# A change to a kernel

A Trainium2 kernel in Tile for eight cores. Each change is traced through the code before it is run; then its result is given, and at the end why.

## The inputs

From the reference program:

~~~python
kernel_name = 'mk_adj_preln_d4_adj_128_3b6f30'
~~~

The reference program's inputs, by name, type and shape, before any split over the cores:

~~~text
x: bfloat16 [32, 512, 128]
adj: bfloat16 [512, 512]
L0_gnn_W: bfloat16 [128, 128]
L0_gnn_b: bfloat16 [128]
L1_gnn_w3_w: bfloat16 [128, 256]
L1_gnn_w3_b: bfloat16 [128]
L1_gnn_u3_w: bfloat16 [128, 128]
L1_gnn_u3_b: bfloat16 [128]
L1_gnn_w4_w: bfloat16 [128, 256]
L1_gnn_w4_b: bfloat16 [128]
L1_gnn_w5_w: bfloat16 [128, 256]
L1_gnn_w5_b: bfloat16 [128]
L1_gnn_u5_w: bfloat16 [128, 128]
L1_gnn_u5_b: bfloat16 [128]
L2_gnn_W: bfloat16 [128, 128]
L2_gnn_a_src: bfloat16 [128, 1]
L2_gnn_a_dst: bfloat16 [128, 1]
L3_gnn_w: bfloat16 [128, 128]
L3_gnn_a_src: bfloat16 [128]
L3_gnn_a_dst: bfloat16 [128]
~~~

## The kernel

This version passes the check below.

~~~python
from contextlib import ExitStack
from concourse import mybir
from concourse.masks import make_identity
BF = mybir.dt.bfloat16
F32 = mybir.dt.float32
ALU = mybir.AluOpType
AF = mybir.ActivationFunctionType
NB, T, D, N = 4, 4, 128, 512
STEPS = 5
INF = float("inf")
DMA_X1 = True
DMA_HT = True
DMA_X2 = True
DMA_X3 = set()
L1BN = {0, 1, 2, 3}
FOLD_R = False
PRI = [[100 * b + 10 * k for k in range(9)] for b in range(NB)]
SHARED = dict(m=4, tr=4, r=4, rh=4, tz=4, z=4, hv=4, d=4, zd=4, v=3, e=3, em=3, el=3, hhT=4, xT=4, sq=4, bb=4, h0=4, ag=4, x0T=4, P=3, R=6)
def input_shard_spec():
    return {"x": (("core_a", "core_b", "hbm"), None, None)}
class Bank:
    def __init__(self):
        self.uses = 0
        self.left = 0
        self.idx = None
        self.tile = None
class Op:
    __slots__ = ("opts", "deps", "alloc", "uses", "prio", "name", "finish", "eng", "fn", "start", "idx")
ENG = {"P": "PE", "A": "A", "V": "V", "G": "G", "Q": "Q"}
PLAN = """
0G 1G 64V 237V 65V 410V 13P 2A 17P 3V 4A 5V 15P 66V 14V 18A 11P 67G 6V 16A 411V 12A 238V 7G 68V 412V 583V 69A 51P 47P 413G 41P 239V 23V 39P 49P 43P
25V 45P 24V 26V 57P 240G 8V 21A 19V 414V 48A 40V 42A 9P 20V 50A 22V 46A 415V 52A 53P 70P 10A 44A 241V 584V 416P 242A 71V 585V 54V 72P 586G 417V 58V
243P 73A 33V 587V 27V 34G 588A 30V 74Q 75V 418P 35G 244V 59P 55P 76V 419A 245P 56V 77V 421V 420Q 78G 589P 246A 60V 422V 247Q 61G 79V 248V 80A 62P 423V
590V 424G 249V 591P 31V 81Q 425V 250V 32V 82P 251G 426V 592A 593Q 83A 252V 594V 428P 427Q 253A 28V 595V 29G 84P 36V 85P 596V 63V 86P 597G 37V 87A 254Q
255P 429A 89V 38G 90V 88P 598V 256A 430P 599V 91P 92A 431P 432P 94A 257P 93G 258P 600Q 433A 259P 95V 601P 260A 96V 435V 97V 434P 436V 602A 98Q 261P
262V 437P 438A 263V 603P 604P 440A 439G 264P 605P 265A 441V 267A 442V 266G 99P 443V 606A 268V 444Q 101P 608V 269V 100A 607P 609V 270V 611A 102P 103P
104A 271Q 610P 612V 613A 105P 106V 445P 107V 109A 614V 615V 447P 110V 446A 108P 616G 272P 111A 112V 448P 617Q 273V 449P 113G 450A 274P 275P 452V 451P
277A 276P 453V 114V 455A 454P 279V 278P 115Q 280V 457A 618P 456V 282A 458V 281P 459V 619A 283G 620P 460V 284A 621P 461Q 116P 623A 285G 625V 118P 117A
626V 622P 286V 624P 627P 287V 628A 119P 120P 288Q 462P 121A 629G 630A 123V 124V 122P 463A 464P 631V 125P 126A 632V 465P 466P 128A 633V 289P 127V 634Q
467A 129V 130V 291P 290A 468P 469V 131V 472A 292P 470V 132Q 293P 294A 471P 473V 635P 474A 296V 297V 475V 295P 298P 636V 476V 299A 637P 133P 301A 300G
477V 302V 135P 478Q 134A 638P 303V 639P 640A 136P 304V 137P 138A 305Q 641P 642V 643V 645A 139P 140V 644P 141V 143A 479P 646V 647A 144V 481P 480A 648V
142P 306P 649V 145A 650V 146V 482P 651Q 307A 483P 147V 308P 484A 148V 309P 310P 149Q 311A 485P 486V 487V 489A 312P 313V 488P 314V 316A 652P 490G 491A
317V 315P 492V 653A 150P 493V 318A 494V 152P 319V 151A 495Q 654P 655P 320V 656P 657A 153P 321V 154P 155A 322Q 658P 659V 660V 662A 156P 157V 661P 158V
160A 496P 663V 664A 161V 159P 497A 665V 498P 323P 666V 162A 667V 163V 499P 668Q 324A 500P 164V 325P 501A 165V 326P 327P 166Q 328A 168P 503V 504V 502P
169A 173V 329P 505P 506A 669P 330V 331V 508A 507G 167V 174P 333A 175P 509V 170P 670A 510V 671P 171V 332P 334V 172G 672P 511V 335A 673P 514P 512Q 674A
336V 176V 515A 519V 337V 675P 179A 177A 516P 178A 679A 181P 180G 676V 517V 520P 338V 182A 521P 518G 680V 339Q 341P 677V 183A 184V 678P 513G 346A 185V
522V 188V 186V 523A 189V 681A 347P 187G 527P 190V 524A 348P 525A 682V 528A 191V 342A 526G 530V 192P 683G 529A 531V 195P 536V 193V 534V 343P 537G 194A
196V 684V 197A 344V 535V 685Q 687P 532V 345G 198A 533V 692A 538P 199V 340G 200V 688A 541P 349V 539V 201V 350A 540A 689P 686V 202P 542V 352A 354P 690V
351A 543V 203A 353G 693P 694P 355V 691G 544A 204P 356V 205A 209A 357V 695V 545V 206P 358V 696A 207V 697A 210P 546V 698A 208G 211P 363V 700P 361V 359V
701A 547G 362V 212V 360V 213A 214A 215A 703V 217P 364V 216G 548P 218V 699G 365P 219A 549V 704G 220V 368P 366V 221V 550P 367A 369V 226V 551A 224V 227G
222V 555A 552P 225V 223V 370A 556P 553V 557P 707V 554G 702A 232P 709V 705V 708V 228P 233V 710G 371A 706V 558V 229V 234V 560A 559A 561A 230A 372V 563P
562G 235V 714P 373V 564A 231V 374V 711P 565A 236G 566V 375P 715V 567V 712V 716A 376V 568V 713A 377P 570V 569G 572V 378A 571V 573V 717A 379P 382A 574P
380V 718V 381G 719V 578P 575V 720V 383P 576V 384P 579V 721P 385V 577G 580V 386A 388A 387A 390P 722A 581V 389G 391V 582G 723P 392A 393V 394V 728A 397V
395V 398G 724A 729P 399V 396V 730P 725P 400V 726V 401P 727G 405P 402V 403A 731V 406V 407V 733A 734A 404V 732A 735G 736P 408V 738V 409G 737A 739V 740V
741V 745V 742G 743V 746V 744V 751P 747P 752V 753V 748V 754G 749V 750V 755G
"""
LIMIT = 28.0
LAT = {"PE": 210, "A": 150, "V": 150, "G": 150, "D": 0, "Q": 1930}
BIAS = {"PE": 0.0, "A": 0.0, "V": 0.5, "G": 0.0, "D": 0.0, "Q": 0.0}
class Sched:
    def __init__(self):
        self.ops = []
    def op(self, name, prio, deps, opts, alloc=(), uses=()):
        o = Op()
        o.name, o.prio, o.deps, o.opts, o.alloc = name, prio, [d for d in deps if d is not None], opts, list(alloc)
        o.uses = list(dict.fromkeys([*alloc, *uses]))
        for b in o.uses:
            b.uses += 1
        o.finish = None
        o.idx = len(self.ops)
        self.ops.append(o)
        return o
    def run(self, nbanks=8):
        free = {"PE": 0.0, "A": 1400.0, "V": 0.0, "G": 300.0, "D": 0.0, "Q": 0.0}
        banks = [0.0] * nbanks
        for o in self.ops:
            for b in o.uses:
                b.left = b.uses
        order = []
        for tok in PLAN.split():
            o, e = self.ops[int(tok[:-1])], ENG[tok[-1]]
            eng, dur, fn = next(c for c in o.opts if c[0] == e)
            t = max(free[eng], sorted(banks)[len(o.alloc) - 1] if o.alloc else 0.0)
            for d in o.deps:
                t = max(t, d.finish + (0 if eng == d.eng == "PE" else 130 if eng == d.eng else LAT[d.eng]))
            assert t < INF
            o.start, o.finish, o.eng, o.fn = t, t + dur, eng, fn
            free[eng] = o.finish
            for b in o.alloc:
                b.idx = min(range(nbanks), key=lambda k: banks[k])
                banks[b.idx] = INF
            for b in o.uses:
                b.left -= 1
                if b.left == 0:
                    banks[b.idx] = o.finish + 150
            order.append(o)
        assert len(order) == len(self.ops)
        self.makespan = max(o.finish for o in order)
        return order
def kernel(tc, ins, outs):
    nc = tc.nc
    V, A, G, PE = nc.vector, nc.scalar, nc.gpsimd, nc.tensor
    ET = mybir.EngineType
    out = outs[0]
    S = Sched()
    with (
        tc.sbuf_pool(name="const", bufs=1) as cp,
        tc.sbuf_pool(name="work", bufs=2) as wp,
        tc.psum_pool(name="ps", bufs=1) as pp,
    ):
        def bank_tile(b, dtype=F32):
            b.tile = pp.tile([128, N], dtype, tag=f"bank{b.idx}", name=f"bank{b.idx}")
            return b.tile
        def wt(b, tag, shape=(128, N), dtype=BF, bufs=2):
            if tag in SHARED:
                return wp.tile(list(shape), dtype, tag=tag, name=tag, bufs=SHARED[tag])
            return wp.tile(list(shape), dtype, tag=f"{tag}{b}", name=f"{tag}{b}", bufs=bufs)
        x0 = [cp.tile([128, T, D], BF, name=f"x0_{b}") for b in range(NB)]
        adj = cp.tile([128, T, N], BF, name="adj")
        for b in range(NB):
            nc.scalar.dma_start(out=x0[b][:], in_=ins["x"][b].rearrange("(p t) d -> p t d", p=128))
            if b == 0:
                nc.sync.dma_start(out=adj[:], in_=ins["adj"].rearrange("(p t) m -> p t m", p=128))
        W0 = cp.tile([128, 128], BF, name="W0")
        w345 = cp.tile([128, 3, 256], BF, name="w345")
        u35 = cp.tile([128, 2, 128], BF, name="u35")
        wg = cp.tile([128, 2, 128], BF, name="wg")
        rows = cp.tile([9, 128], BF, name="rows")
        b0 = cp.tile([1, 128], BF, name="b0")
        nc.sync.dma_start(out=W0[:], in_=ins["L0_gnn_W"][:, :])
        nc.sync.dma_start(out=b0[:], in_=ins["L0_gnn_b"][:].unsqueeze(0))
        for i, k in enumerate(("w3", "w4", "w5", "u3", "u5")):
            nc.sync.dma_start(out=rows[i:i + 1, :], in_=ins[f"L1_gnn_{k}_b"][:].unsqueeze(0))
        nc.sync.dma_start(out=rows[5:6, :], in_=ins["L2_gnn_a_dst"].rearrange("a b -> b a"))
        nc.sync.dma_start(out=rows[6:7, :], in_=ins["L2_gnn_a_src"].rearrange("a b -> b a"))
        nc.sync.dma_start(out=rows[7:8, :], in_=ins["L3_gnn_a_dst"][:].unsqueeze(0))
        nc.sync.dma_start(out=rows[8:9, :], in_=ins["L3_gnn_a_src"][:].unsqueeze(0))
        for i, k in enumerate(("w3", "w4", "w5")):
            nc.sync.dma_start(out=w345[:, i, :], in_=ins[f"L1_gnn_{k}_w"][:, :])
        for i, k in enumerate(("u3", "u5")):
            nc.sync.dma_start(out=u35[:, i, :], in_=ins[f"L1_gnn_{k}_w"][:, :])
        nc.sync.dma_start(out=wg[:, 0, :], in_=ins["L2_gnn_W"][:, :])
        nc.sync.dma_start(out=wg[:, 1, :], in_=ins["L3_gnn_w"][:, :])
        def loaded(t):
            o = S.op("load", -1e9, [], [("D", 0, lambda: None)])
            o.finish, o.eng, o.start = t, "D", t
            S.ops.remove(o)
            return o
        ld_x = [loaded(4600 + 450 * b) for b in range(NB)]
        ld_adj = loaded(6400)
        ld_w = loaded(9500)
        ident = cp.tile([128, 128], BF, name="ident")
        nident = cp.tile([128, 128], BF, name="nident")
        nhalf = cp.tile([128, T], F32, name="nhalf")
        Cm = cp.tile([128, 128], BF, name="Cm")
        onec = cp.tile([128, 1], BF, name="onec")
        AT = cp.tile([128, T, N], BF, name="AT")
        m2 = cp.tile([128, T, N], BF, name="m2")
        m3 = cp.tile([128, T, N], BF, name="m3")
        deg = cp.tile([128, T], F32, name="deg")
        deg1 = cp.tile([128, T], F32, name="deg1")
        dinv = cp.tile([128, T], F32, name="dinv")
        dinvb = cp.tile([128, T], BF, name="dinvb")
        dinvB = cp.tile([128, N], BF, name="dinvB")
        AT0 = cp.tile([128, T, N], BF, name="AT0")
        onerow = cp.tile([1, 128], BF, name="onerow")
        junk = cp.tile([128, N], BF, name="junk")
        junk2 = cp.tile([128, N], BF, name="junk2")
        cols = cp.tile([128, 9], BF, name="cols")
        bz = cp.tile([128, 3], F32, name="bz")
        gt = [cp.tile([128, T, 129], BF, name=f"g{b}") for b in range(NB)]
        x1 = [cp.tile([128, T, D], BF, name=f"x1_{b}") for b in range(NB)]
        x2 = [cp.tile([128, T, D], BF, name=f"x2_{b}") for b in range(NB)]
        x3 = [cp.tile([128, T, D], BF, name=f"x3_{b}") for b in range(NB)]
        x4 = [cp.tile([128, T, D], BF, name=f"x4_{b}") for b in range(NB)]
        every = [cp.tile([128, 8, T * D], BF, name=f"every{b}") for b in range(NB)]
        def bl(t):
            return slice(t * 128, (t + 1) * 128)
        def f_ident():
            make_identity(nc, ident[:])
            G.memset(nhalf[:], -0.5)
        o_id = S.op("ident", -1000, [], [("G", 600, f_ident)])
        def f_C():
            G.memset(Cm[:], -1.0 / 128)
            G.memset(onec[:], 1.0 / 128)
            G.memset(onerow[:], 1.0)
            G.tensor_tensor(Cm[:], Cm[:], ident[:], ALU.add)
            G.tensor_scalar(nident[:], ident[:], -1.0, 0.0, ALU.mult, ALU.add)
        o_C = S.op("C", -500, [o_id], [("G", 1050, f_C)])
        def f_deg(E, t):
            if E is A:
                A.activation(junk[:], adj[:, t, :], AF.Copy, accum_out=deg[:, t:t + 1])
            else:
                V.tensor_scalar(junk2[:], adj[:, t, :], 1.0, 0.0, ALU.mult, ALU.add, accum_out=deg[:, t:t + 1])
        o_deg = [S.op("deg", -900, [ld_adj], [("A", 612, lambda t=t: f_deg(A, t)), ("V", 335, lambda t=t: f_deg(V, t))]) for t in range(T)]
        o_deg1 = S.op("deg1", -900, o_deg, [("V", 75, lambda: V.tensor_scalar(deg1[:], deg[:], 1.0, None, ALU.add))])
        o_dinv = S.op("dinv", -900, [o_deg1, o_id], [("G", 990, lambda: G.tensor_tensor(dinv[:], deg1[:], nhalf[:], ALU.pow))])
        o_dinvb = S.op("dinvb", -700, [o_dinv], [("V", 75, lambda: V.tensor_copy(dinvb[:], dinv[:]))])
        bk_db = Bank()
        def f_db():
            bank_tile(bk_db, BF)
            for t in range(T):
                PE.transpose(bk_db.tile[:, bl(t)], dinvb[:, t:t + 1].to_broadcast([128, 128]), ident[:])
        o_db = S.op("db", -700, [o_dinvb], [("PE", 430, f_db)], alloc=[bk_db])
        o_dB = S.op("dB", -700, [o_db], [("V", 331, lambda: V.tensor_copy(dinvB[:], bk_db.tile[:])), ("A", 478, lambda: A.copy(dinvB[:], bk_db.tile[:]))], uses=[bk_db])
        adjv = adj[:].rearrange("p a (m t) -> p a t m", t=T)
        o_AT = []
        for t in range(T):
            bk = Bank()
            def f(t=t, bk=bk):
                bank_tile(bk, BF)
                for a in range(T):
                    PE.transpose(bk.tile[:, bl(a)], adjv[:, a, t, :], ident[:])
            o1 = S.op("adjT", -800, [ld_adj, o_id], [("PE", 430, f)], alloc=[bk])
            def fv(t=t, bk=bk):
                V.tensor_copy(AT[:, t, :], bk.tile[:])
            def fa(t=t, bk=bk):
                A.copy(AT[:, t, :], bk.tile[:])
            o_AT.append(S.op("ATev", -800, [o1], [("V", 331, fv), ("A", 478, fa)], uses=[bk]))
        def f_at0(E, t):
            if E is A:
                A.activation(AT0[:, t, :], AT[:, t, :], AF.Copy, scale=dinv[:, t:t + 1])
            else:
                V.tensor_scalar(AT0[:, t, :], AT[:, t, :], dinv[:, t:t + 1], None, ALU.mult)
        def f_at0d(t):
            V.scalar_tensor_tensor(AT0[:, t, bl(t)], ident[:], dinv[:, t:t + 1], AT0[:, t, bl(t)], ALU.mult, ALU.add)
        o_AT0 = []
        for t in range(T):
            o = S.op("AT0", -800, [o_AT[t], o_dinv], [("V", 263, lambda t=t: f_at0(V, t)), ("A", 613, lambda t=t: f_at0(A, t))])
            o_AT0.append(S.op("AT0d", -800, [o, o_id], [("V", 200, lambda t=t: f_at0d(t))]))
        def f_m3(t):
            V.tensor_scalar(m3[:, t, :], AT[:, t, :], 0.0, None, ALU.is_gt)
        def f_m2d(E, t):
            tmp = wp.tile([128, 128], F32, tag=f"tmpm{t}", name="tmpm", bufs=1)
            E.tensor_tensor(tmp[:], AT[:, t, bl(t)], ident[:], ALU.add)
            E.tensor_scalar(m2[:, t, bl(t)], tmp[:], 0.0, 1.0, ALU.is_gt, ALU.mult)
        o_m3, o_m2 = [], []
        for t in range(T):
            o_m3.append(S.op("m3", 500, [o_AT[t]], [("V", 202, lambda t=t: f_m3(t))]))
            o = S.op("m2", 500, [o_m3[t]], [("G", 550, lambda t=t: G.tensor_copy(m2[:, t, :], m3[:, t, :])), ("V", 140, lambda t=t: V.tensor_copy(m2[:, t, :], m3[:, t, :]))])
            o_m2.append(S.op("m2d", 500, [o], [("G", 1000, lambda t=t: f_m2d(G, t)), ("V", 350, lambda t=t: f_m2d(V, t))]))
        bk_rows = Bank()
        def f_rows():
            bank_tile(bk_rows, BF)
            PE.transpose(bk_rows.tile[:, 0:9], rows[:], ident[0:9, 0:9])
        def f_cols():
            V.tensor_copy(cols[:], bk_rows.tile[:, 0:9])
            V.tensor_tensor(bz[:, 0:1], cols[:, 0:1], cols[:, 3:4], ALU.add)
            V.tensor_tensor(bz[:, 1:2], cols[:, 1:2], cols[:, 3:4], ALU.add)
            V.tensor_tensor(bz[:, 2:3], cols[:, 2:3], cols[:, 4:5], ALU.add)
            V.tensor_scalar(bz[:, 0:2], bz[:, 0:2], 0.5, None, ALU.mult)
        o_rows = S.op("rows", -300, [ld_w, o_id], [("PE", 30, f_rows)], alloc=[bk_rows])
        o_cols = S.op("cols", -300, [o_rows], [("V", 600, f_cols)], uses=[bk_rows])
        def tr_weights(name, terms, prio, minus=(), scale=None):
            o = cp.tile([128, 128], BF, name=name)
            bk = Bank()
            def f():
                bank_tile(bk)
                every_ = [(a, ident) for a in terms] + [(a, nident) for a in minus]
                for i, (a, m) in enumerate(every_):
                    PE.matmul(bk.tile[:, 0:128], lhsT=a, rhs=m[:], start=(i == 0), stop=(i == len(every_) - 1))
            def f_ev(E):
                if scale is not None:
                    A.activation(o[:], bk.tile[:, 0:128], AF.Copy, scale=scale)
                else:
                    (E.copy if E is A else E.tensor_copy)(o[:], bk.tile[:, 0:128])
            o1 = S.op("wT", prio, [ld_w, o_id], [("PE", 107 * (len(terms) + len(minus)), f)], alloc=[bk])
            o2 = S.op("wTe", prio, [o1], [("A", 200, lambda: f_ev(A))] + ([("V", 258, lambda: f_ev(V))] if scale is None else []), uses=[bk])
            return o, o2
        W0T, o_W0T = tr_weights("W0T", [W0[:]], -400)
        def halves(i):
            return [w345[:, i, 0:128], w345[:, i, 128:256]]
        WrT, o_Wr = tr_weights("WrT", halves(1), -350)
        WzrT, o_Wzr = tr_weights("WzrT", halves(0), -350, minus=halves(1))
        WhT, o_Wh = tr_weights("WhT", halves(2), -350)
        U3T, o_U3 = tr_weights("U3T", [u35[:, 0, :]], -350)
        U5T, o_U5 = tr_weights("U5T", [u35[:, 1, :]], -350, scale=0.5 if FOLD_R else None)
        wa, o_wa = [], []
        for l in range(2):
            wgT, o_ = tr_weights(f"wgT{l}", [wg[:, l, :]], 400)
            w_ = cp.tile([128, 2], BF, name=f"wa{l}")
            bk = Bank()
            def f(bk=bk, l=l, wgT=wgT):
                bank_tile(bk)
                PE.matmul(bk.tile[:, 0:2], lhsT=wgT[:], rhs=cols[:, 5 + 2 * l:7 + 2 * l], start=True, stop=True)
            o1 = S.op("wa", 400, [o_, o_cols], [("PE", 30, f)], alloc=[bk])
            o_wa.append(S.op("wae", 400, [o1], [("V", 150, lambda bk=bk, w_=w_: V.tensor_copy(w_[:], bk.tile[:, 0:2]))], uses=[bk]))
            wa.append(w_)
        flag = cp.tile([1, 1], mybir.dt.int32, name="flag")
        wsq = cp.tile([128, 4], BF, name="wsq")
        wmax = cp.tile([1, 1], F32, name="wmax")
        bk_f = Bank()
        def f_wsq():
            for l in range(2):
                G.tensor_tensor(wsq[:, 2 * l:2 * l + 2], wa[l][:], wa[l][:], ALU.mult)
        o_wsq = S.op("wsq", 600, [*o_wa], [("G", 350, f_wsq)])
        def f_fm():
            bank_tile(bk_f)
            PE.matmul(bk_f.tile[0:1, 0:4], lhsT=onec[:], rhs=wsq[:], start=True, stop=True)
        o_fm = S.op("fm", 600, [o_wsq, o_C], [("PE", 60, f_fm)], alloc=[bk_f])
        def f_flag():
            V.tensor_reduce(wmax[:], bk_f.tile[0:1, 0:4], axis=mybir.AxisListType.X, op=ALU.max)
            V.tensor_scalar(flag[:], wmax[:], (LIMIT / D) ** 2, None, ALU.is_le)
        S.op("flag", 600, [o_fm], [("V", 300, f_flag)], uses=[bk_f])
        def center(b, pr, terms, deps):
            pc, pv_ = Bank(), Bank()
            d = {}
            def f_c():
                bank_tile(pc)
                for i, t in enumerate(terms):
                    PE.matmul(pc.tile[:], lhsT=Cm[:], rhs=t["t"][:], start=(i == 0), stop=(i == len(terms) - 1))
            o_c = S.op("c", pr, [*deps, o_C], [("PE", 264 * len(terms), f_c)], alloc=[pc])
            def f_sq():
                d["sq"] = wt(b, "sq")
                A.activation(d["sq"][:], pc.tile[:], AF.Square)
            o_sq = S.op("sq", pr, [o_c], [("A", 478, f_sq)], uses=[pc])
            def f_var():
                bank_tile(pv_)
                for t in range(T):
                    PE.matmul(pv_.tile[:, t:t + 1], lhsT=d["sq"][:, bl(t)], rhs=onec[:], start=True, stop=True)
            o_var = S.op("var", pr, [o_sq], [("PE", 240, f_var)], alloc=[pv_])
            def f_ve():
                d["ve"] = wt(b, "ve", (128, T), F32)
                V.tensor_scalar(d["ve"][:], pv_.tile[:, 0:T], 1e-5, None, ALU.add)
            o_ve = S.op("ve", pr, [o_var], [("V", 75, f_ve)], uses=[pv_])
            def f_pow():
                d["r"] = wt(b, "rstd", (128, T), F32)
                G.tensor_tensor(d["r"][:], d["ve"][:], nhalf[:], ALU.pow)
            o_r = S.op("pow", pr, [o_ve], [("G", 990, f_pow)])
            return pc, o_c, d, o_r
        def norm_tok(b, pr, xT, o_xT, tag):
            _, _, d, o_r = center(b, pr, [xT], [o_xT])
            pk = Bank()
            res = {}
            def f_k():
                bank_tile(pk)
                for t in range(T):
                    PE.matmul(pk.tile[:, bl(t)], lhsT=xT["t"][:, bl(t)], rhs=Cm[:], start=True, stop=True)
            o_k = S.op("ck", pr + .1, [o_xT, o_C], [("PE", 280, f_k)], alloc=[pk])
            def f_app(E):
                res["t"] = wt(b, tag)
                r = d["r"]
                for t in range(T):
                    if E is A:
                        A.activation(res["t"][:, bl(t)], pk.tile[:, bl(t)], AF.Relu, scale=r[:, t:t + 1])
                    else:
                        V.tensor_scalar(res["t"][:, bl(t)], pk.tile[:, bl(t)], r[:, t:t + 1], 0.0, ALU.mult, ALU.max)
            o = S.op("app", pr, [o_k, o_r], [("V", 1035, lambda: f_app(V)), ("A", 1005, lambda: f_app(A))], uses=[pk])
            return res, o
        def norm_bn(b, pr, x, o_x, tag):
            d = {}
            def f_st(k):
                if k == 0:
                    d["st"] = wt(b, "st", (128, T, 6), F32)
                    d["mv"] = wt(b, "mv", (128, T, 2), F32)
                for t in (2 * k, 2 * k + 1):
                    V.bn_stats(d["st"][:, t, :], x[:, t, :])
                for t in (2 * k, 2 * k + 1):
                    V.bn_aggr(d["mv"][:, t, :], d["st"][:, t, :])
            o = S.op("bn", pr, [o_x], [("V", 560, lambda: f_st(0))])
            o = S.op("bn", pr, [o], [("V", 560, lambda: f_st(1))])
            def f_ve():
                d["ve"] = wt(b, "ve", (128, T), F32)
                V.tensor_scalar(d["ve"][:], d["mv"][:, :, 1], 1e-5, None, ALU.add)
            o = S.op("ve", pr, [o], [("V", 75, f_ve)])
            def f_pow():
                d["r"] = wt(b, "rstd", (128, T), F32)
                G.tensor_tensor(d["r"][:], d["ve"][:], nhalf[:], ALU.pow)
            o = S.op("pow", pr, [o, o_id], [("G", 990, f_pow)])
            def f_q():
                d["q"] = wt(b, "nmr", (128, T), F32)
                V.scalar_tensor_tensor(d["q"][:], d["mv"][:, :, 0], -1.0, d["r"][:], ALU.mult, ALU.mult)
            o_r = S.op("nmr", pr, [o], [("V", 75, f_q)])
            res = {}
            def f_app(E):
                res["t"] = wt(b, tag)
                for t in range(T):
                    if E is A:
                        A.activation(res["t"][:, bl(t)], x[:, t, :], AF.Relu, bias=d["q"][:, t:t + 1], scale=d["r"][:, t:t + 1])
                    else:
                        E.tensor_scalar(res["t"][:, bl(t)], x[:, t, :], d["r"][:, t:t + 1], d["q"][:, t:t + 1], ALU.mult, ALU.add)
                if E is V:
                    V.tensor_scalar(res["t"][:], res["t"][:], 0.0, None, ALU.max)
            return res, S.op("app", pr, [o_r], [("V", 1094, lambda: f_app(V)), ("A", 1548, lambda: f_app(A))])
        def tr4(b, srcf, pr, deps, tag, dma=False):
            box = {}
            if dma:
                def f_dma():
                    box["t"] = wt(b, tag)
                    nc.sync.dma_start_transpose(out=box["t"][:].rearrange("p (t d) -> p t d", t=T), in_=srcf())
                o = S.op("dtr", pr, deps, [("Q", 450, f_dma)])
                dma_trs.append(o)
                return box, o
            bk = Bank()
            def f():
                bank_tile(bk, BF)
                s = srcf()
                for t in range(T):
                    PE.transpose(bk.tile[:, bl(t)], s[:, bl(t)], ident[:])
            o = S.op("tr", pr, deps, [("PE", 270, f)], alloc=[bk])
            def f_ev(E):
                box["t"] = wt(b, tag)
                (E.copy if E is A else E.tensor_copy)(box["t"][:], bk.tile[:])
            o = S.op("trev", pr, [o], [("V", 331, lambda: f_ev(V)), ("A", 478, lambda: f_ev(A))], uses=[bk])
            return box, o
        dma_trs = []
        def flat(t):
            return t[:].rearrange("p t d -> p (t d)")
        def layer0(b, pr):
            h0, o = norm_bn(b, pr, x0[b], ld_x[b], "h0")
            bk = Bank()
            def f_agg():
                bank_tile(bk)
                for t in range(T):
                    PE.matmul(bk.tile[:], lhsT=h0["t"][:, bl(t)], rhs=AT0[:, t, :], start=(t == 0), stop=(t == T - 1))
            o = S.op("agg0", pr, [o, *o_AT0], [("PE", 1056, f_agg)], alloc=[bk])
            ag = {}
            def f_ev():
                ag["t"] = wt(b, "ag")
                V.tensor_tensor(ag["t"][:], bk.tile[:], dinvB[:], ALU.mult)
            o = S.op("ag", pr, [o, o_dB], [("V", 602, f_ev)], uses=[bk])
            by = Bank()
            def f_y():
                bank_tile(by)
                for t in range(T):
                    PE.matmul(by.tile[:, bl(t)], lhsT=ag["t"][:, bl(t)], rhs=W0T[:], start=True, stop=False)
                    PE.matmul(by.tile[:, bl(t)], lhsT=onerow[:], rhs=b0[:], start=False, stop=False)
                    PE.matmul(by.tile[:, bl(t)], lhsT=ident[:], rhs=x0[b][:, t, :], start=False, stop=True)
            o = S.op("y0", pr, [o, o_W0T, o_C], [("PE", 830, f_y)], alloc=[by])
            def f_x1(E):
                (E.copy if E is A else E.tensor_copy)(flat(x1[b]), by.tile[:])
            return S.op("x1", pr, [o], [("A", 478, lambda: f_x1(A)), ("V", 598, lambda: f_x1(V))], uses=[by])
        x1T, o_x1T = [None] * NB, [None] * NB
        def l1_start(b, pr, dep):
            x1T[b], o_x1T[b] = tr4(b, lambda: flat(x1[b]), pr, [dep], "x1T", dma=DMA_X1)
            if b in L1BN:
                h, o = norm_bn(b, pr, x1[b], dep, "htok")
            else:
                h, o = norm_tok(b, pr, x1T[b], o_x1T[b], "htok")
            bt, o_t = tr4(b, lambda: h["t"], pr, [o], "hT", dma=DMA_HT)
            return h, o, bt, o_t
        def l1_step(b, s, pr, state):
            h, o_h, ht, o_ht = state
            pm, pr_, ph, pt = Bank(), Bank(), Bank(), Bank()
            d = {}
            def f_ah():
                bank_tile(pm)
                for t in range(T):
                    PE.matmul(pm.tile[:], lhsT=h["t"][:, bl(t)], rhs=AT[:, t, :], start=(t == 0), stop=(t == T - 1))
            o_ah = S.op("Ah", pr, [o_h, *o_AT], [("PE", 1056, f_ah)], alloc=[pm])
            def f_m(E):
                d["m"] = wt(b, "m")
                (E.copy if E is A else E.tensor_copy)(d["m"][:], pm.tile[:])
            o_m = S.op("m", pr, [o_ah], [("A", 478, lambda: f_m(A)), ("V", 598, lambda: f_m(V))], uses=[pm])
            def f_ur():
                bank_tile(pr_)
                PE.matmul(pr_.tile[:], lhsT=U3T[:], rhs=ht["t"][:], start=True, stop=False)
            o_ur = S.op("Ur", pr + .1, [o_ht, o_ah, o_U3], [("PE", 264, f_ur)], alloc=[pr_])
            o_wr = S.op("Wr", pr, [o_m, o_ur, o_Wr], [("PE", 264, lambda: PE.matmul(pr_.tile[:], lhsT=WrT[:], rhs=d["m"][:], start=False, stop=True))], uses=[pr_])
            def f_wh():
                bank_tile(ph)
                PE.matmul(ph.tile[:], lhsT=WhT[:], rhs=d["m"][:], start=True, stop=False)
                if FOLD_R:
                    PE.matmul(ph.tile[:], lhsT=U5T[:], rhs=ht["t"][:], start=False, stop=False)
            o_wh = S.op("Wh", pr + .2, [o_wr, o_Wh, o_U5], [("PE", 528 if FOLD_R else 264, f_wh)], alloc=[ph])
            def f_r():
                d["tr"] = wt(b, "tr")
                A.activation(d["tr"][:], pr_.tile[:], AF.Tanh, bias=bz[:, 1:2], scale=0.5)
            o_r = S.op("tr_", pr, [o_wr, o_cols], [("A", 571, f_r)], uses=[pr_])
            o_wz = S.op("Wz", pr + .1, [o_r, o_Wzr], [("PE", 264, lambda: PE.matmul(pr_.tile[:], lhsT=WzrT[:], rhs=d["m"][:], start=False, stop=True, skip_group_check=True))], uses=[pr_])
            def f_r2():
                d["r"] = wt(b, "r")
                V.tensor_scalar(d["r"][:], d["tr"][:], 0.5, 0.5, ALU.mult, ALU.add)
            def f_rh():
                d["rh"] = wt(b, "rh")
                V.tensor_tensor(d["rh"][:], d["tr" if FOLD_R else "r"][:], ht["t"][:], ALU.mult)
            o_r2 = o_r if FOLD_R else S.op("r", pr, [o_r], [("V", 202, f_r2)])
            o_rh = S.op("rh", pr, [o_r2, o_ht], [("V", 335, f_rh)])
            o_u5 = S.op("U5", pr, [o_rh, o_wh, o_U5], [("PE", 264, lambda: PE.matmul(ph.tile[:], lhsT=U5T[:], rhs=d["rh"][:], start=False, stop=True))], uses=[ph])
            def f_z():
                d["tz"] = wt(b, "tz")
                A.activation(d["tz"][:], pr_.tile[:], AF.Tanh, bias=bz[:, 0:1], scale=0.5)
            o_z = S.op("tz", pr + .1, [o_wz, o_cols], [("A", 571, f_z)], uses=[pr_])
            def f_z2(E):
                d["z"] = wt(b, "z")
                E.tensor_scalar(d["z"][:], d["tz"][:], 0.5, 0.5, ALU.mult, ALU.add)
            o_z2 = S.op("z", pr + .1, [o_z], [("G", 590, lambda: f_z2(G)), ("V", 202, lambda: f_z2(V))])
            def f_hv():
                d["hv"] = wt(b, "hv")
                A.activation(d["hv"][:], ph.tile[:], AF.Tanh, bias=bz[:, 2:3])
            o_hv = S.op("hv", pr, [o_u5], [("A", 571, f_hv)], uses=[ph])
            hn = {}
            def f_d(E):
                d["d"] = wt(b, "d")
                E.tensor_tensor(d["d"][:], d["hv"][:], ht["t"][:], ALU.subtract)
            def f_zd(E):
                d["zd"] = wt(b, "zd")
                E.tensor_tensor(d["zd"][:], d["d"][:], d["z"][:], ALU.mult)
            def f_hn(E):
                hn["t"] = wt(b, "hT")
                E.tensor_tensor(hn["t"][:], d["zd"][:], ht["t"][:], ALU.add)
            def vg(f):
                return [("V", 335, lambda: f(V)), ("G", 1110, lambda: f(G))]
            o_d = S.op("d", pr, [o_hv], vg(f_d))
            o_zd = S.op("zd", pr, [o_d, o_z2], vg(f_zd))
            o_hn = S.op("hn", pr, [o_zd], vg(f_hn))
            if s < STEPS - 1:
                hk, o_hk = tr4(b, lambda: hn["t"], pr, [o_hn], "htok", dma=True)
                return hk, o_hk, hn, o_hn
            if DMA_X2:
                hk, o_hk = tr4(b, lambda: hn["t"], pr + 3, [o_hn], "htok", dma=True)
                o = S.op("x2", pr + 3, [o_hk], [("V", 335, lambda: V.tensor_tensor(flat(x2[b]), hk["t"][:], flat(x1[b]), ALU.add)),
                                                ("G", 1110, lambda: G.tensor_tensor(flat(x2[b]), hk["t"][:], flat(x1[b]), ALU.add))])
                return hn, o_hn, o
            def f_tr():
                bank_tile(pt, BF)
                for t in range(T):
                    PE.transpose(pt.tile[:, bl(t)], hn["t"][:, bl(t)], ident[:])
            o = S.op("tr", pr, [o_hn], [("PE", 270, f_tr)], alloc=[pt])
            o = S.op("x2", pr + 3, [o], [("V", 602, lambda: V.tensor_tensor(flat(x2[b]), pt.tile[:], flat(x1[b]), ALU.add))], uses=[pt])
            return hn, o_hn, o
        def gat(b, l, pr, terms, deps, o_xin, xin, xout, mask, o_mask):
            pc, o_c, d, o_r = center(b, pr, terms, deps)
            pw, pa, pb, p0, p1 = Bank(), Bank(), Bank(), Bank(), Bank()
            def f_hh(E):
                d["hT"] = wt(b, "hhT")
                if E is A:
                    A.activation(d["hT"][:], pc.tile[:], AF.Relu)
                else:
                    V.tensor_scalar(d["hT"][:], pc.tile[:], 0.0, None, ALU.max)
            o_hT = S.op("hh", pr, [o_c], [("V", 598, lambda: f_hh(V)), ("A", 478, lambda: f_hh(A))], uses=[pc])
            def f_pa():
                bank_tile(pa)
                for t in range(T):
                    PE.matmul(pa.tile[:, 2 * t:2 * t + 2], lhsT=d["hT"][:, bl(t)], rhs=wa[l][:], start=True, stop=True)
            o_pa = S.op("pa", pr, [o_hT, o_wa[l]], [("PE", 240, f_pa)], alloc=[pa])
            def f_pw():
                bank_tile(pw)
                for t in range(T):
                    PE.matmul(pw.tile[:, bl(t)], lhsT=d["hT"][:, bl(t)], rhs=wg[:, l, :], start=True, stop=True)
            o_pw = S.op("pw", pr + .1, [o_pa], [("PE", 280, f_pw)], alloc=[pw])
            def f_sd():
                d["sd"] = wt(b, "sd", (128, T, 2), F32)
                V.tensor_tensor(d["sd"][:], pa.tile[:, 0:8].rearrange("p (t k) -> p t k", k=2), d["r"][:].unsqueeze(2).to_broadcast([128, T, 2]), ALU.mult)
            o_sd_ = S.op("sd", pr, [o_pa, o_r], [("V", 77, f_sd)], uses=[pa])
            def f_be():
                d["be"] = wt(b, "be", (128, T))
                A.activation(d["be"][:], d["sd"][:, :, 1], AF.Exp, scale=-0.8)
            o_be = S.op("be", pr, [o_sd_], [("A", 98, f_be)])
            def f_ex():
                d["F"] = wt(b, "F", (128, T), F32)
                A.activation(d["F"][:], d["sd"][:, :, 0], AF.Exp)
            o_F = S.op("F", pr + .1, [o_sd_], [("A", 98, f_ex)])
            def f_q():
                d["q"] = wt(b, "q", (128, T), F32)
                A.activation(d["q"][:], d["sd"][:, :, 0], AF.Exp, scale=-0.8)
            o_q = S.op("q", pr + .1, [o_sd_], [("A", 98, f_q)])
            def f_w():
                d["w"] = wt(b, "w", (128, T), F32)
                G.tensor_tensor(d["w"][:], d["F"][:], d["r"][:], ALU.mult)
                G.tensor_copy(gt[b][:, :, 128], d["F"][:])
            o_w = S.op("w", pr + .2, [o_F], [("G", 360, f_w)])
            def f_pb():
                bank_tile(pb, BF)
                for t in range(T):
                    PE.transpose(pb.tile[:, bl(t)], d["be"][:, t:t + 1].to_broadcast([128, 128]), ident[:])
            o_pb = S.op("pb", pr, [o_be], [("PE", 280, f_pb)], alloc=[pb])
            def f_bb(E):
                d["bb"] = wt(b, "bb")
                (E.copy if E is A else E.tensor_copy)(d["bb"][:], pb.tile[:])
            o_bb = S.op("bb", pr, [o_pb], [("A", 478, lambda: f_bb(A)), ("V", 331, lambda: f_bb(V))], uses=[pb])
            def f_g(E):
                if E is A:
                    for t in range(T):
                        A.activation(gt[b][:, t, 0:128], pw.tile[:, bl(t)], AF.Copy, scale=d["w"][:, t:t + 1])
                else:
                    V.tensor_tensor(gt[b][:, :, 0:128], pw.tile[:].rearrange("p (t d) -> p t d", t=T), d["w"][:].unsqueeze(2).to_broadcast([128, T, 128]), ALU.mult)
            o_g = S.op("g", pr + .2, [o_pw, o_w], [("A", 1004, lambda: f_g(A)), ("V", 670, lambda: f_g(V))], uses=[pw])
            o_P = []
            for j in range(T):
                def f_R(j=j):
                    if j == 0:
                        d["P"] = wt(b, "P", (128, T, N), bufs=1)
                    R = wt(b, "R")
                    d[f"R{j}"] = R
                    V.tensor_scalar(R[:], d["bb"][:], d["q"][:, j:j + 1], 1.0, ALU.mult, ALU.max)
                o_R = S.op("R", pr, [o_bb, o_q] + o_P[:1], [("V", 263, f_R)])
                def f_P(E, j=j):
                    E.tensor_tensor(d["P"][:, j, :], d[f"R{j}"][:], mask[:, j, :], ALU.mult)
                o_P.append(S.op("P", pr, [o_R, o_mask[j]], [("V", 335, lambda f_P=f_P: f_P(V)), ("G", 1110, lambda f_P=f_P: f_P(G))]))
            pv = [p0, p1]
            o_post = []
            for k in range(2):
                def f_at(k=k):
                    bank_tile(pv[k])
                    pt = pv[k].tile[:].rearrange("p (i c) -> p i c", i=2)
                    for i in range(2):
                        for j in range(T):
                            PE.matmul(pt[:, i, 0:129], lhsT=d["P"][:, j, bl(2 * k + i)], rhs=gt[b][:, j, :], start=(j == 0), stop=(j == T - 1))
                o_at = S.op("at", pr + .1 * k, [*o_P, o_g], [("PE", 560, f_at)], alloc=[pv[k]])
                def f_rec(k=k):
                    rec = wt(b, f"rec{k}", (128, 2), F32)
                    V.reciprocal(rec[:], pv[k].tile[:].rearrange("p (i c) -> p i c", i=2)[:, :, 128])
                    d[f"rec{k}"] = rec
                o_rec = S.op("rec", pr, [o_at], [("V", 80, f_rec)], uses=[pv[k]])
                def f_v(E, k=k):
                    if "v" not in d:
                        d["v"] = wt(b, "v", (128, T, D))
                    pt = pv[k].tile[:].rearrange("p (i c) -> p i c", i=2)
                    if E is A:
                        for i in range(2):
                            A.activation(d["v"][:, 2 * k + i, :], pt[:, i, 0:128], AF.Copy, scale=d[f"rec{k}"][:, i:i + 1])
                    else:
                        V.tensor_tensor(d["v"][:, 2 * k:2 * k + 2, :], pt[:, :, 0:128], d[f"rec{k}"][:].unsqueeze(2).to_broadcast([128, 2, 128]), ALU.mult)
                o = S.op("v", pr, [o_rec], [("V", 340, lambda f_v=f_v: f_v(V)), ("A", 502, lambda f_v=f_v: f_v(A))], uses=[pv[k]])
                if l == 1:
                    def f_o(E, k=k):
                        E.tensor_tensor(xout[:, 2 * k:2 * k + 2, :], d["v"][:, 2 * k:2 * k + 2, :], xin[:, 2 * k:2 * k + 2, :], ALU.add)
                    o = S.op("x4", pr, [o, o_xin], [("V", 202, lambda f_o=f_o: f_o(V)), ("G", 625, lambda f_o=f_o: f_o(G))])
                o_post.append(o)
            if l == 1:
                return o_post
            def f_e():
                d["e"] = wt(b, "e", (128, T, D))
                A.activation(d["e"][:], d["v"][:], AF.Exp)
            o_e = S.op("e", pr, o_post, [("A", 530, f_e)])
            def f_em():
                d["em"] = wt(b, "em", (128, T, D))
                V.tensor_scalar(d["em"][:], d["e"][:], 1.0, -1.0, ALU.min, ALU.add)
            def f_el():
                d["el"] = wt(b, "el", (128, T, D))
                V.tensor_tensor(d["el"][:], d["em"][:], d["v"][:], ALU.max)
            o = S.op("em", pr, [o_e], [("V", 202, f_em)])
            o = S.op("el", pr, [o], [("V", 335, f_el)])
            return S.op("x3", pr, [o, o_xin], [("V", 335, lambda: V.tensor_tensor(xout[:], d["el"][:], xin[:], ALU.add)),
                                        ("G", 1110, lambda: G.tensor_tensor(xout[:], d["el"][:], xin[:], ALU.add))])
        with ExitStack() as stack:
            fin, col, sends = [], [], []
            for b in range(NB):
                pri = PRI[b]
                o = layer0(b, pri[0])
                state = l1_start(b, pri[1], o)
                for s in range(STEPS):
                    state = l1_step(b, s, pri[2 + s], state)
                hn, o_hn, o_x2 = state
                o = gat(b, 0, pri[7], [x1T[b], hn], [o_hn, o_x1T[b]], o_x2, x2[b], x3[b], m2, o_m2)
                xT, o_xT = tr4(b, lambda b=b: flat(x3[b]), pri[8], [o], "xT", dma=b in DMA_X3)
                o = gat(b, 1, pri[8], [xT], [o_xT], o, x3[b], x4[b], m3, o_m3)
                def f_send(b=b):
                    if not col:
                        col.append(stack.enter_context(tc.collective(replica_groups=[list(range(8))], shared_outs=[e[:] for e in every], sems=NB)))
                    cc = col[0]
                    inc = cc.remote_dma_broadcast_einops(every[b][:], x4[b][:].rearrange("p t d -> p (t d)"), remote_sem=cc.sems[b], repeat="R p f -> S p R f")
                    fin.append((b, inc))
                sends.append(S.op("send", pri[8] + 1, o, [("G", 100, f_send)]))
            for o in sends:
                o.deps += dma_trs
            order = S.run()
            with tc.manual_schedule(engines={ET.PE, ET.Activation, ET.DVE, ET.Pool, ET.SP}):
                for o in order:
                    o.fn()
            cc = col[0]
            for b, inc in fin:
                cc.wait_inc(cc.sems[b], inc, acquire=[every[b][:]])
        ov = out.rearrange("(r b) (p t) d -> b p r (t d)", r=8, p=128)
        for b, _ in fin:
            nc.sync.dma_start(out=ov[b], in_=every[b][:])
        def ps(i, dtype=F32):
            return pp.tile([128, N], dtype, tag=f"bank{i}", name=f"bank{i}")
        def sb(name, shape, dtype=F32):
            return wp.tile(list(shape), dtype, tag="s_" + name, name="s_" + name, bufs=1)
        def sw(tag):
            return wt(0, tag)
        def gat_safe(l, xin, xout):
            h = sw("m")[:].rearrange("p (t d) -> p t d", t=T)
            for t in range(T):
                st, mv, r = sb("st", [128, 6]), sb("mv", [128, 2]), sb("r", [128, 1])
                V.bn_stats(st[:], xin[:, t, :])
                V.bn_aggr(mv[:], st[:])
                V.tensor_scalar(r[:], mv[:, 1:2], 1e-5, None, ALU.add)
                G.tensor_tensor(r[:], r[:], nhalf[:, 0:1], ALU.pow)
                V.tensor_scalar(h[:, t, :], xin[:, t, :], mv[:, 0:1], r[:], ALU.subtract, ALU.mult)
            V.tensor_scalar(h, h, 0.0, None, ALU.max)
            pt, hT = ps(0, BF), sw("tr")
            for t in range(T):
                PE.transpose(pt[:, bl(t)], h[:, t, :], ident[:])
            V.tensor_copy(hT[:], pt[:])
            pw, g = ps(1), sw("r")[:].rearrange("p (t d) -> p t d", t=T)
            for t in range(T):
                PE.matmul(pw[:, bl(t)], lhsT=hT[:, bl(t)], rhs=wg[:, l, :], start=True, stop=True)
            V.tensor_copy(g.rearrange("p t d -> p (t d)"), pw[:])
            pd = ps(2)
            PE.matmul(pd[:], lhsT=wa[l][:, 0:1].to_broadcast([128, 128]), rhs=hT[:], start=True, stop=True)
            dm, ee = [wp.tile([128, 2, N], F32, tag="P", name="P", bufs=3) for _ in range(2)]
            dst, mk, e, e2 = dm[:, 0, :], dm[:, 1, :], ee[:, 0, :], ee[:, 1, :]
            V.tensor_copy(dst, pd[:])
            for t in range(T):
                p_s, src = ps(3), sb("src", [128, 1])
                PE.matmul(p_s[:, 0:1], lhsT=hT[:, bl(t)], rhs=wa[l][:, 1:2], start=True, stop=True)
                V.tensor_copy(src[:], p_s[:, 0:1])
                V.tensor_scalar(e, dst, src[:], None, ALU.add)
                V.tensor_scalar(e2, e, 0.2, None, ALU.mult)
                V.tensor_tensor(e, e, e2, ALU.max)
                mk4 = mk.rearrange("p (t m) -> p t m", t=T)
                V.tensor_copy(mk4, adjv[:, t, :, :])
                if l == 0:
                    V.tensor_tensor(mk4[:, t, :], mk4[:, t, :], ident[:], ALU.add)
                V.tensor_scalar(mk, mk, 0.0, None, ALU.is_gt)
                V.tensor_tensor(e, e, mk, ALU.mult)
                V.tensor_scalar(mk, mk, -1.0, 1e30, ALU.add, ALU.mult)
                V.tensor_tensor(e, e, mk, ALU.add)
                mx, sm, P = sb("mx", [128, 1]), sb("sm", [128, 1]), sw("rh")
                V.tensor_reduce(mx[:], e, axis=mybir.AxisListType.X, op=ALU.max)
                V.tensor_scalar(mx[:], mx[:], -1.0, None, ALU.mult)
                A.activation(P[:], e, AF.Exp, bias=mx[:], accum_out=sm[:])
                V.reciprocal(sm[:], sm[:])
                pp_, PT = ps(4, BF), sw("tz")
                for j in range(T):
                    PE.transpose(pp_[:, bl(j)], P[:, bl(j)], ident[:])
                V.tensor_copy(PT[:], pp_[:])
                po, v = ps(5), sb("v", [128, D])
                for j in range(T):
                    PE.matmul(po[:, 0:128], lhsT=PT[:, bl(j)], rhs=g[:, j, :], start=(j == 0), stop=(j == T - 1))
                V.tensor_scalar(v[:], po[:, 0:128], sm[:], None, ALU.mult)
                if l == 0:
                    ex = sb("ex", [128, D])
                    A.activation(ex[:], v[:], AF.Exp)
                    V.tensor_scalar(ex[:], ex[:], 1.0, -1.0, ALU.min, ALU.add)
                    V.tensor_tensor(v[:], v[:], ex[:], ALU.max)
                V.tensor_tensor(xout[:, t, :], v[:], xin[:, t, :], ALU.add)
        safe = nc.values_load(flag[0:1, 0:1], min_val=0, max_val=1)
        with tc.If(safe == 0):
            for b in range(NB):
                gat_safe(0, x2[b], x3[b])
                gat_safe(1, x3[b], x4[b])
            with tc.collective(replica_groups=[list(range(8))], shared_outs=[e[:] for e in every], sems=1) as cc2:
                inc = 0
                for b in range(NB):
                    inc += cc2.remote_dma_broadcast_einops(every[b][:], x4[b][:].rearrange("p t d -> p (t d)"), remote_sem=cc2.sems[0], repeat="R p f -> S p R f")
                cc2.wait_inc(cc2.sems[0], inc, acquire=[e[:] for e in every])
            for b in range(NB):
                nc.sync.dma_start(out=ov[b], in_=every[b][:])
~~~

## The check

Each version is built for the chip and then run in the instruction-level simulator with its race detector on. The run must end, and the outputs must be finite and agree with the reference within bounds. A version can fail by a data race, a semaphore race, a deadlock, NaN or inf, wrong values, a read of memory that it has not written, or a refusal by the build. The simulator fills memory that was never written with NaN and refuses most reads of bytes that still belong to an earlier tile. Tile gives a tile its slot at its first write; tiles of one tag take their slots in the order in which the code first writes them, while other ready work may be reordered; a deadlock over slots is found when the kernel is built.

## Change 1, to the kernel above

~~~diff
--- before.py
+++ after.py
@@ -1,5 +1,8 @@
 from contextlib import ExitStack
 from concourse import mybir
+from concourse.libnrt import PhysicalAddress
+from concourse.libnrt import logical_to_physical_core_id
+from concourse.replica_groups import get_dma_mask_from_physical
 from concourse.masks import make_identity
 BF = mybir.dt.bfloat16
 F32 = mybir.dt.float32
@@ -634,6 +637,18 @@
             o = S.op("el", pr, [o], [("V", 335, f_el)])
             return S.op("x3", pr, [o, o_xin], [("V", 335, lambda: V.tensor_tensor(xout[:], d["el"][:], xin[:], ALU.add)),
                                         ("G", 1110, lambda: G.tensor_tensor(xout[:], d["el"][:], xin[:], ALU.add))])
+        def send(cc, b):
+            total = 0
+            for arm in tc.SwitchCoreId([ET.Pool], n=128):
+                rank = arm.logical % 8
+                to = logical_to_physical_core_id(arm.logical - rank, arm.node_id_4)
+                dst = PhysicalAddress.from_phys(to, node_id=arm.node_id_4)
+                mask = get_dma_mask_from_physical(int(arm), to)
+                cc.remote_dma(every[b][:, rank, :], flat(x4[b]), remote_sem=cc.sems[b], pid=dst.pnc, routing_id=dst.rid, dma_engine_mask=mask)
+                if rank == 0:
+                    total = 0
+                    cc.wait_inc(cc.sems[b], 8 * bin(mask).count("1"), acquire=[every[b][:]])
+            return total
         with ExitStack() as stack:
             fin, col, sends = [], [], []
             for b in range(NB):
@@ -650,7 +665,7 @@
                     if not col:
                         col.append(stack.enter_context(tc.collective(replica_groups=[list(range(8))], shared_outs=[e[:] for e in every], sems=NB)))
                     cc = col[0]
-                    inc = cc.remote_dma_broadcast_einops(every[b][:], x4[b][:].rearrange("p t d -> p (t d)"), remote_sem=cc.sems[b], repeat="R p f -> S p R f")
+                    inc = send(cc, b)
                     fin.append((b, inc))
                 sends.append(S.op("send", pri[8] + 1, o, [("G", 100, f_send)]))
             for o in sends:
@@ -660,8 +675,6 @@
                 for o in order:
                     o.fn()
             cc = col[0]
-            for b, inc in fin:
-                cc.wait_inc(cc.sems[b], inc, acquire=[every[b][:]])
         ov = out.rearrange("(r b) (p t) d -> b p r (t d)", r=8, p=128)
         for b, _ in fin:
             nc.sync.dma_start(out=ov[b], in_=every[b][:])
~~~

### Trace

1. The diff, hunk by hunk.
 - Hunk 1 adds three imports for physical core ids, addresses and DMA masks.
 - Hunk 2 adds `send(cc, b)`, a Pool-side switch over 128 core ids. It touches `every[b][:, rank, :]`, `x4[b]` and `cc.sems[b]`, with a `wait_inc` inside one kind of arm.
 - Hunk 3 replaces the broadcast in `f_send` by `inc = send(cc, b)`.
 - Hunk 4 removes the loop `for b, inc in fin: cc.wait_inc(...)`, the only earlier acquire of `every[b]` on the fast path.
 - No pool tag, PSUM bank or tile shape changes, so no space sum is needed.

2. Op indices and the moment of sending. Setup takes indices 0 to 63 and each batch takes 173 ops, since `PLAN` starts batch work at 64, 237, 410 and 583. The sends are therefore 236, 409, 582 and 755, and the plan holds `236G`, `409G`, `582G` and `755G`, in that order on Pool. `o` passed as dependencies is `o_post`, the two `x4` halves, and `o.deps += dma_trs` is still there. The source `x4[b]` is complete in the plan's order before each send. The `x4` halves may run on V or G, and Tile orders the read from its access history. This closes on `S.op("send", pri[8] + 1, o, ...)`.

3. Shapes. `flat(x4[b])` is `t[:].rearrange("p t d -> p (t d)")`, giving [128, 512]. `every[b]` is [128, 8, 512], so `every[b][:, rank, :]` is [128, 512]. Both are BF. Rank runs 0 to 7 from `arm.logical % 8`, so slot 7 ends at 8 × 512 elements, the end of the row. Partitions come from dim 0 on both sides. The shapes agree and nothing leaves the tile.

4. Who receives? The line is `to = logical_to_physical_core_id(arm.logical - rank, arm.node_id_4)`.
 - Logical 0: rank 0, target logical 0.
 - Logical 3: rank 3, target logical 3 − 3 = 0.
 - Logical 7: rank 7, target logical 0.
 - Logical 11, for a second group: rank 3, target 8.
 Every member therefore sends to the group's rank 0 and to nobody else. Each arm contains exactly one `remote_dma`, with no loop over destinations. The removed call had `repeat="R p f -> S p R f"`, a broadcast from each sender to every core. For b = 0 after the change, rank 0 receives slots 0 to 7, while ranks 1 to 7 receive no slot.

5. Do the eight writes on rank 0 overlap? Sender r writes slot r, which is 1024 bytes per partition starting at 1024·r. Slots 0, 3 and 7 start at 0, 3072 and 7168. They are disjoint, so the writes need no mutual order. `remote_sem=cc.sems[b]` differs per b, so four batches in flight do not share a count. The Trainium skill's DMA page warns that in-flight DMAs sharing one semaphore make intermediate values meaningless. Here the wait is intended for the total of all eight senders, which is the safe use if the counts agree.

6. Does the count agree? `8 * bin(mask).count("1")` uses rank 0's own mask, from `get_dma_mask_from_physical(int(arm), to)` with both arguments the same core. Ranks 1 to 7 compute masks from other pairs. Equal popcounts give exactly the needed total. Unequal ones could leave a wait that is early, or one that is never met. The function body is not printed, so this remains unproven and carries no verdict.

7. Can the wait inside the arm hang? On rank 0, Pool stops at 236 until all eight cores have sent b = 0, then continues to 409 and so on. Ranks 1 to 7 skip the branch `if rank == 0:` and need nothing from that branch on rank 0 before their own sends. Rank 0's own `remote_dma` is issued before its wait. There is no circular wait among the four batches. Other engines on rank 0 may stall behind later Pool ops, but those ops follow Pool's own queue and progress resumes. No cycle appears. The result `total` is always 0 and is used only as the unused second member of `fin`.

8. Who orders the output read on rank 0? The acquire names `every[b][:]`, so `nc.sync.dma_start(out=ov[b], in_=every[b][:])` has the wait to follow. Rank 0 gets all eight slots before it stores, assuming step 6's counts.

9. The same store on ranks 1 to 7. The line after the scheduled part is
 `for b, _ in fin: nc.sync.dma_start(out=ov[b], in_=every[b][:])`
 It sits outside `SwitchCoreId` and outside any rank test, so every core runs it four times. Which line writes `every[b]` on rank 3? The tile comes from `cp.tile([128, 8, T * D], BF, name=f"every{b}")`, with no memset. The own slot is not copied locally either: rank 3's arm writes into rank 0's memory through `dst.pnc`. The remaining writer is the broadcast inside `tc.If(safe == 0)`, which comes after this store and runs only when the flag is 0. So rank 3 reads 128 × 8 × 512 elements that nobody wrote.

10. Is that read saved by the fallback? With `flag` equal to 1 the body is skipped and the unwritten bytes remain in `out`. With `flag` equal to 0, `out` is overwritten later, but the first store has still read unwritten bytes. Either way the read takes place.

11. What does the machine show for it? The check says never-written memory is NaN, and it names a read of unwritten memory as a failure. On ranks 1 to 7 the whole `out` would be NaN. Whether the check compares all eight cores' outputs or only rank 0's is not in the printed lines, and that is the main way through to a pass.

12. Weighing. The certain fault is the unguarded store of `every[b]` on seven of eight cores, with no writer and no wait, on every schedule. The possible fault is a count mismatch in `8 * bin(mask).count("1")`. The forecast is failure by a read of never-written memory in the final `every[b]` stores, surfacing as NaN; a pass is conceivable only if the other cores' stores are not inspected.

Verdict before the run: it reads memory that it has not written, or goes out of bounds (chance of passing: 30 in 100).

### Result

The version read memory that it had not written, or went out of bounds.

~~~text
concourse.bass_interp.WorkerFailure: Worker process crashed during simulation: 2 (exit code 1), 3 (exit code 1), 4 (exit code 1), 6 (exit code 1), 7 (exit code 1), 8 (exit code 1)
Worker 2 raised RuntimeError: Attempt to read data for sbuf tensor every0_176 (id: 56) accessed memory that's uninitialized
(The other workers' errors are in this exception's `raised`, and on stderr.)
~~~

## Why change 1 failed

Another version passed the same check. Against the failing version:

~~~diff
--- before.py
+++ after.py
@@ -118,6 +118,7 @@
             if tag in SHARED:
                 return wp.tile(list(shape), dtype, tag=tag, name=tag, bufs=SHARED[tag])
             return wp.tile(list(shape), dtype, tag=f"{tag}{b}", name=f"{tag}{b}", bufs=bufs)
+        pid = nc.sync.partition_id()
         x0 = [cp.tile([128, T, D], BF, name=f"x0_{b}") for b in range(NB)]
         adj = cp.tile([128, T, N], BF, name="adj")
         for b in range(NB):
@@ -647,7 +648,8 @@
                 cc.remote_dma(every[b][:, rank, :], flat(x4[b]), remote_sem=cc.sems[b], pid=dst.pnc, routing_id=dst.rid, dma_engine_mask=mask)
                 if rank == 0:
                     total = 0
-                    cc.wait_inc(cc.sems[b], 8 * bin(mask).count("1"), acquire=[every[b][:]])
+                    ranks = [logical_to_physical_core_id(arm.logical + r, arm.node_id_4) for r in range(8)]
+                    cc.wait_inc(cc.sems[b], sum(bin(get_dma_mask_from_physical(r, to)).count("1") for r in ranks), acquire=[every[b][:]])
             return total
         with ExitStack() as stack:
             fin, col, sends = [], [], []
@@ -676,8 +678,9 @@
                     o.fn()
             cc = col[0]
         ov = out.rearrange("(r b) (p t) d -> b p r (t d)", r=8, p=128)
-        for b, _ in fin:
-            nc.sync.dma_start(out=ov[b], in_=every[b][:])
+        with tc.If(pid == 0):
+            for b, _ in fin:
+                nc.sync.dma_start(out=ov[b], in_=every[b][:])
         def ps(i, dtype=F32):
             return pp.tile([128, N], dtype, tag=f"bank{i}", name=f"bank{i}")
         def sb(name, shape, dtype=F32):
~~~

The decisive rule comes from the message: a `dma_start` read of SBUF bytes never written is refused. `every0` comes from `cp.tile([128, 8, T * D], BF, name=f"every{b}")` with no memset. After the change its only fast-path writer is `cc.remote_dma(every[b][:, rank, :], ...)`, aimed at `to = logical_to_physical_core_id(arm.logical - rank, ...)`, the group's first core. All eight slots land there and none on the other seven.

Yet `nc.sync.dma_start(out=ov[b], in_=every[b][:])` runs on every core. The count announced in the rank-0 arm does not help: the join pads the other arms up to it, so the store's wait is met on cores that received nothing. The first store, b = 0, then reads unwritten `every0`. The message lists workers 2, 3, 4, 6, 7 and 8; worker 5 is not listed and its end is not shown.

In the passing kernel the broadcast pushed every slot to every core, and the removed `wait_inc` loop acquired each tile.

The repair's `pid = nc.sync.partition_id()` and `with tc.If(pid == 0):` keep the store on the receiving core. That cures the read, but the others' `out` stays unwritten on this path. On a chip (not run) the failing version would store leftover SBUF bytes into `out` on seven cores; whether anyone uses those is not printed.

The trace in hindsight. The forecast was right; step 9 decided it.

Step 2, "in that order on Pool": `PLAN` has `236G`, `582G`, `409G`, `755G`.

Step 7, "Pool stops at 236 until all eight cores have sent b = 0, then continues to 409": `wait_inc` as called here executes nothing and holds no engine, and 582 comes next.

Step 12, "no wait": the join pads the other arms to the largest count, so the store has a wait, met without data. Step 12, "a pass is conceivable only if the other cores' stores are not inspected": the read itself is refused. This settles step 11's doubt. Step 11, "the whole `out` would be NaN", and step 12, "surfacing as NaN": the message shows the read itself stopped with an error, so no NaN from it reached `out`.

Step 6 rested on an unprinted mask function. The message does not settle that count; the passing version does not have the single-mask count.

To carry over. When a broadcast is replaced by a gather to one core, check every later read of the receive buffer on the cores that no longer receive, since a count padded at the join can let the read proceed without data.
